# Finer splitting of x, parameter folding moved to GpSimd, and the rounded hidden activation written by ScalarE

A Trainium2 kernel in raw Bass, reviewed for correctness before it was run.

## The reference

~~~python
import numpy as np
import jax
import jax.numpy as jnp
def _softmax(x, axis=-1):
    return jax.nn.softmax(x, axis=axis)
def _gelu(x):
    return jax.nn.gelu(x, approximate=True)
def _silu(x):
    return jax.nn.silu(x)
def _sigmoid(x):
    return jax.nn.sigmoid(x)
def _layernorm(x, axis=-1, eps=1e-05):
    m = jnp.mean(x, axis=axis, keepdims=True)
    v = jnp.var(x, axis=axis, keepdims=True)
    return (x - m) / jnp.sqrt(v + eps)
def _scatter_add(tgt, idx, src, axis=0):
    return tgt.at[idx].add(src)
def _segment_sum(src, seg, n):
    return jax.ops.segment_sum(src, seg, n)
kernel_name = 'mk_rec_standalone_d1_rec_r8_40817f'
def setup_inputs(seed: int=0):
    np.random.seed(seed)
    _w = jnp.asarray
    def _rec_inputs():
        import jax
        import jax.numpy as jnp
        _rk = jax.random.key(seed)
        r_x = -7.10856e-05 + 0.999911 * jax.random.normal(jax.random.fold_in(_rk, 1), (2048, 512, 64), jnp.float32)
        return r_x
    r_x = _rec_inputs()
    def _L0_rec_setup():
        import jax, jax.numpy as jnp
        import numpy as np
        B, DIM, C = (256, 512, 64)
        INTER = DIM // 4
        EPS = 1e-05
        key = jax.random.key(seed)
        ks = jax.random.split(key, 14)
        def n(k, shape, scale=0.05):
            return jax.random.normal(k, shape, dtype=jnp.float32) * scale
        return {'x': jax.random.normal(ks[0], (B, DIM, C), dtype=jnp.float32), 'W1': n(ks[1], (C, INTER, DIM)), 'b1': n(ks[2], (C, INTER)), 'g1': 1.0 + n(ks[3], (C, INTER)), 'be1': n(ks[4], (C, INTER)), 'm1': n(ks[5], (C, INTER)), 'v1': jax.random.uniform(ks[6], (C, INTER), dtype=jnp.float32, minval=0.5, maxval=1.5), 'W2': n(ks[7], (C, DIM, INTER)), 'b2': n(ks[8], (C, DIM)), 'g2': 1.0 + n(ks[9], (C, DIM)), 'be2': n(ks[10], (C, DIM)), 'm2': n(ks[11], (C, DIM)), 'v2': jax.random.uniform(ks[12], (C, DIM), dtype=jnp.float32, minval=0.5, maxval=1.5)}
    _L0_rec_all = _L0_rec_setup()
    _L0_rec_in = {k: v for k, v in _L0_rec_all.items() if k in ('W1', 'b1', 'g1', 'be1', 'm1', 'v1', 'W2', 'b2', 'g2', 'be2', 'm2', 'v2')}
    del _L0_rec_all
    return {'r_x': r_x, 'L0_rec_W1': _L0_rec_in['W1'], 'L0_rec_b1': _L0_rec_in['b1'], 'L0_rec_g1': _L0_rec_in['g1'], 'L0_rec_be1': _L0_rec_in['be1'], 'L0_rec_m1': _L0_rec_in['m1'], 'L0_rec_v1': _L0_rec_in['v1'], 'L0_rec_W2': _L0_rec_in['W2'], 'L0_rec_b2': _L0_rec_in['b2'], 'L0_rec_g2': _L0_rec_in['g2'], 'L0_rec_be2': _L0_rec_in['be2'], 'L0_rec_m2': _L0_rec_in['m2'], 'L0_rec_v2': _L0_rec_in['v2']}
def reference(r_x, L0_rec_W1, L0_rec_b1, L0_rec_g1, L0_rec_be1, L0_rec_m1, L0_rec_v1, L0_rec_W2, L0_rec_b2, L0_rec_g2, L0_rec_be2, L0_rec_m2, L0_rec_v2):
    import jax
    import jax.numpy as jnp
    def _L0_rec_ref(x, W1, b1, g1, be1, m1, v1, W2, b2, g2, be2, m2, v2):
        import jax, jax.numpy as jnp
        import numpy as np
        B, DIM, C = (256, 512, 64)
        INTER = DIM // 4
        EPS = 1e-05
        h = jnp.einsum('bdc,cid->bci', x, W1) + b1[None]
        h = (h - m1[None]) * (g1[None] * jax.lax.rsqrt(v1 + EPS)[None]) + be1[None]
        h = jax.nn.relu(h)
        y = jnp.einsum('bci,cdi->bcd', h, W2) + b2[None]
        y = (y - m2[None]) * (g2[None] * jax.lax.rsqrt(v2 + EPS)[None]) + be2[None]
        w = jax.nn.sigmoid(jnp.transpose(y, (0, 2, 1)))
        return w
    y = _L0_rec_ref(r_x, L0_rec_W1, L0_rec_b1, L0_rec_g1, L0_rec_be1, L0_rec_m1, L0_rec_v1, L0_rec_W2, L0_rec_b2, L0_rec_g2, L0_rec_be2, L0_rec_m2, L0_rec_v2)
    return y
_drawn_inputs = setup_inputs
def setup_inputs(seed=0):
    import zlib
    import numpy as np
    out = dict(_drawn_inputs(seed))
    spreads = {}
    factors = {'L0_rec_b1': 5.655,
     'L0_rec_g1': 4.964,
     'L0_rec_be1': 5.901,
     'L0_rec_m1': 5.695,
     'L0_rec_g2': 200.0,
     'L0_rec_be2': 24.283,
     'L0_rec_v2': 21.806}
    for name, (base, spread) in spreads.items():
        noise = np.random.default_rng([zlib.crc32(name.encode()), seed]).standard_normal(out[name].shape)
        drawn = base * np.exp(spread * noise) if base else spread * noise
        out[name] = jnp.asarray(drawn.astype(out[name].dtype))
    for name, factor in factors.items():
        out[name] = (out[name] * factor).astype(out[name].dtype)
    return out
~~~

## The kernel before

This version passed the check below.

~~~python
from contextlib import ExitStack
import concourse.bass as bass
from concourse import mybir
P = 128
F32 = mybir.dt.float32
F32R = mybir.dt.float32r
ALU = mybir.AluOpType
ACT_FN = mybir.ActivationFunctionType
EPS = 1e-5
NB = 512
X_SLOTS = 4
H_SLOTS = 2
W_SLOTS = 2
CH_PER_BODY = 2
LOAD_LEAD = 6
SPLIT_LEAD = 3
HALVES = 1
DMA = 16
KINDS = 5
def build(nc, x, weights, params, out, channels, dim, inter, blocks):
    J = dim // P
    Q = blocks
    UNITS = channels * Q
    U_BODY = CH_PER_BODY * Q
    BODIES = channels // CH_PER_BODY
    FW = J * inter
    GROUPS = 1 + J
    assert inter == P and U_BODY % X_SLOTS == 0 and U_BODY % H_SLOTS == 0
    assert CH_PER_BODY == W_SLOTS and BODIES >= 3
    with ExitStack() as ctx:
        def sb(name, shape, dt=F32):
            return ctx.enter_context(nc.sbuf_tensor(name, shape, dt))
        def sem(name):
            return ctx.enter_context(nc.semaphore(name))
        x_raw = sb("x_raw", [P, X_SLOTS, J * NB])
        x_hi = sb("x_hi", [P, X_SLOTS, J * NB], F32R)
        x_lo = sb("x_lo", [P, X_SLOTS, J * NB], F32R)
        w_raw = sb("w_raw", [P, W_SLOTS, 2 * FW])
        w_hi = sb("w_hi", [P, W_SLOTS, 2 * FW], F32R)
        w_lo = sb("w_lo", [P, W_SLOTS, 2 * FW], F32R)
        h_raw = sb("h_raw", [P, H_SLOTS, NB])
        h_hi = sb("h_hi", [P, H_SLOTS, NB], F32R)
        h_lo = sb("h_lo", [P, H_SLOTS, NB], F32R)
        y_out = sb("y_out", [P, X_SLOTS, J * NB])
        par = sb("par", [P, KINDS, channels, GROUPS])
        veps = sb("veps", [P, channels, GROUPS])
        root = sb("root", [P, channels, GROUPS])
        rinv = sb("rinv", [P, channels, GROUPS])
        fix = sb("fix", [P, channels, GROUPS])
        norms = sb("norms", [P, channels, 2, GROUPS])
        norm_now = sb("norm_now", [P, W_SLOTS, 2, GROUPS])
        h_psum = ctx.enter_context(nc.psum_tensor("h_psum", [P, H_SLOTS, NB], F32))
        y_psum = ctx.enter_context(nc.psum_tensor("y_psum", [P, J, NB], F32))
        x_loaded = [sem(f"x_loaded{s}") for s in range(X_SLOTS)]
        w_loaded = [sem(f"w_loaded{s}") for s in range(W_SLOTS)]
        out_stored = [sem(f"out_stored{s}") for s in range(X_SLOTS)]
        par_loaded = sem("par_loaded")
        par_step = sem("par_step")
        root_done = sem("root_done")
        norms_set = sem("norms_set")
        w_hi_done = sem("w_hi_done")
        w_split = sem("w_split")
        x_hi_done = sem("x_hi_done")
        x_split = sem("x_split")
        h_hi_done = sem("h_hi_done")
        h_split = sem("h_split")
        layer1_done = sem("layer1_done")
        h_done = sem("h_done")
        layer2_done = sem("layer2_done")
        y_done = sem("y_done")
        block = ctx.enter_context(nc.Block())
        def bodies(engine, body):
            body(0, first=True)
            with engine.Fori(1, BODIES - 1) as g:
                body(g)
            body(BODIES - 1, last=True)
        @block.sync
        def _(sp):
            def load_weights(channel, slot):
                sp.dma_start(w_raw[:, slot, :], weights[channel, :, :]).then_inc(w_loaded[slot], DMA)
            def load_x(unit, slot):
                sp.dma_start(x_raw[:, slot, :], x[unit, :, :]).then_inc(x_loaded[slot], DMA)
            def body(g, first=False, last=False):
                for k in range(U_BODY):
                    if not (last and k + LOAD_LEAD >= U_BODY):
                        unit = U_BODY * g + k + LOAD_LEAD
                        sp.wait_ge(x_split, HALVES * (unit - X_SLOTS + 1))
                        load_x(unit, (k + LOAD_LEAD) % X_SLOTS)
                    if k % Q == 0 and not last:
                        slot = k // Q
                        sp.wait_ge(w_split, CH_PER_BODY * g + slot + 1)
                        load_weights(CH_PER_BODY * g + slot + W_SLOTS, slot)
                    unit, slot = U_BODY * g + k, k % X_SLOTS
                    if last and k == U_BODY - 1:
                        for j in range(J):
                            cols = slice(j * NB, (j + 1) * NB)
                            sp.wait_ge(y_done, J * unit + j + 1)
                            sp.dma_start(out[unit, :, cols], y_out[:, slot, cols])\
                                .then_inc(out_stored[slot], DMA)
                    else:
                        sp.wait_ge(y_done, J * (unit + 1))
                        sp.dma_start(out[unit, :, :], y_out[:, slot, :]).then_inc(out_stored[slot], DMA)
            load_weights(0, 0)
            load_x(0, 0)
            sp.dma_start(par[:, :, :, :], params).then_inc(par_loaded, DMA)
            load_x(1, 1)
            load_weights(1, 1)
            for u in range(2, LOAD_LEAD):
                if u >= X_SLOTS:
                    sp.wait_ge(x_split, HALVES * (u - X_SLOTS + 1))
                load_x(u, u % X_SLOTS)
            bodies(sp, body)
            for s in range(X_SLOTS):
                stores = UNITS // X_SLOTS + (J - 1 if s == X_SLOTS - 1 else 0)
                sp.wait_ge(out_stored[s], DMA * stores)
        @block.vector
        def _(dve):
            def split_weights(channel, slot, fill, free):
                dve.wait_ge(w_loaded[slot], DMA * fill)
                if free is not None:
                    dve.wait_ge(y_done, free)
                dve.tensor_copy(w_hi[:, slot, :], w_raw[:, slot, :]).then_inc(w_hi_done, 1)
                dve.wait_ge(w_hi_done, channel + 1)
                dve.tensor_tensor(w_lo[:, slot, :], w_raw[:, slot, :], w_hi[:, slot, :].bitcast(F32),
                                  ALU.subtract).then_inc(w_split, 1)
            def set_norm(channel, slot):
                dve.tensor_copy(norm_now[:, slot, :, :], norms[:, bass.ds(channel, 1), :, :])\
                   .then_inc(norms_set, 1)
            def split_x(unit, slot, fill, free):
                dve.wait_ge(x_loaded[slot], DMA * fill)
                if free is not None:
                    dve.wait_ge(layer1_done, free)
                for half in range(HALVES):
                    cols = slice(half * J * NB // HALVES, (half + 1) * J * NB // HALVES)
                    dve.tensor_copy(x_hi[:, slot, cols], x_raw[:, slot, cols]).then_inc(x_hi_done, 1)
                    dve.wait_ge(x_hi_done, HALVES * unit + half + 1)
                    dve.tensor_tensor(x_lo[:, slot, cols], x_raw[:, slot, cols],
                                      x_hi[:, slot, cols].bitcast(F32), ALU.subtract).then_inc(x_split, 1)
            def split_h(unit, slot, free):
                dve.wait_ge(h_done, unit + 1)
                if free is not None:
                    dve.wait_ge(layer2_done, free)
                dve.tensor_copy(h_hi[:, slot, :], h_raw[:, slot, :]).then_inc(h_hi_done, 1)
                dve.wait_ge(h_hi_done, unit + 1)
                dve.tensor_tensor(h_lo[:, slot, :], h_raw[:, slot, :], h_hi[:, slot, :].bitcast(F32),
                                  ALU.subtract).then_inc(h_split, 1)
            steps = [0]
            def step(instruction):
                steps[0] += 1
                instruction.then_inc(par_step, 1)
                dve.wait_ge(par_step, steps[0])
            def norm_parameters():
                b, gamma, beta, mean, var = (par[:, n, :, :] for n in range(KINDS))
                scale, bias = (norms[:, :, n, :] for n in range(2))
                dve.wait_ge(par_loaded, DMA)
                step(dve.tensor_scalar(veps[:, :, :], var, EPS, None, ALU.add))
                dve.wait_ge(root_done, 1)
                step(dve.reciprocal(rinv[:, :, :], root[:, :, :]))
                step(dve.tensor_tensor(fix[:, :, :], rinv[:, :, :], rinv[:, :, :], ALU.mult))
                step(dve.tensor_tensor(fix[:, :, :], fix[:, :, :], veps[:, :, :], ALU.mult))
                step(dve.tensor_scalar(fix[:, :, :], fix[:, :, :], -0.5, 1.5, ALU.mult, ALU.add))
                step(dve.tensor_tensor(rinv[:, :, :], rinv[:, :, :], fix[:, :, :], ALU.mult))
                step(dve.tensor_tensor(scale, gamma, rinv[:, :, :], ALU.mult))
                step(dve.tensor_tensor(bias, b, mean, ALU.subtract))
                step(dve.tensor_tensor(bias, bias, scale, ALU.mult))
                step(dve.tensor_tensor(bias, bias, beta, ALU.add))
            def body(g, first=False, last=False):
                for k in range(U_BODY):
                    if not (last and k + 1 == U_BODY):
                        unit, slot = U_BODY * g + k + 1, (k + 1) % H_SLOTS
                        split_h(unit, slot, None if first and k + 1 < H_SLOTS else J * (unit - H_SLOTS + 1))
                    n = k + SPLIT_LEAD
                    if last and n >= U_BODY - 1:
                        n -= 1
                    if not (last and (k == U_BODY - SPLIT_LEAD - 1 or n >= U_BODY)):
                        unit = U_BODY * g + n
                        split_x(unit, n % X_SLOTS, U_BODY // X_SLOTS * g + n // X_SLOTS + 1,
                                None if first and n < X_SLOTS else unit - X_SLOTS + 1)
                    if k % Q == 1 and not (last and k > Q):
                        n = k // Q + 1
                        slot = n % W_SLOTS
                        channel = CH_PER_BODY * g + n
                        split_weights(channel, slot, g + n // W_SLOTS + 1,
                                      None if first and n < W_SLOTS else J * Q * (channel - W_SLOTS + 1))
                        set_norm(channel, slot)
            split_weights(0, 0, 1, None)
            split_x(0, 0, 1, None)
            norm_parameters()
            set_norm(0, 0)
            split_x(1, 1, 1, None)
            split_h(0, 0, None)
            split_x(2, 2, 1, None)
            bodies(dve, body)
        @block.tensor
        def _(pe):
            def three_passes(acc, w, x_parts, first, last):
                (wh, wl), (xh, xl) = w, x_parts
                pe.matmul(acc, wh, xh, start=first, stop=False)
                pe.matmul(acc, wh, xl, start=False, stop=False)
                return pe.matmul(acc, wl, xh, start=False, stop=last)
            def layer1(unit, k, channel, w_slot, free):
                if k % Q == 0:
                    pe.wait_ge(w_split, channel + 1)
                if free is not None:
                    pe.wait_ge(h_done, free)
                for j in range(J):
                    if j % (J // HALVES) == 0:
                        pe.wait_ge(x_split, HALVES * unit + j // (J // HALVES) + 1)
                    cols, rows = slice(j * NB, (j + 1) * NB), slice(j * inter, (j + 1) * inter)
                    mm = three_passes(h_psum[:, k % H_SLOTS, :],
                                      (w_hi[:, w_slot, rows], w_lo[:, w_slot, rows]),
                                      (x_hi[:, k % X_SLOTS, cols], x_lo[:, k % X_SLOTS, cols]),
                                      j == 0, j == J - 1)
                mm.then_inc(layer1_done, 1)
            def layer2(unit, k, w_slot, first):
                pe.wait_ge(h_split, unit + 1)
                for j in range(J):
                    if not first:
                        pe.wait_ge(y_done, J * (unit - 1) + j + 1)
                    rows = slice(FW + j * P, FW + (j + 1) * P)
                    three_passes(y_psum[:, j, :],
                                 (w_hi[:, w_slot, rows], w_lo[:, w_slot, rows]),
                                 (h_hi[:, k % H_SLOTS, :], h_lo[:, k % H_SLOTS, :]),
                                 True, True).then_inc(layer2_done, 1)
            def body(g, first=False, last=False):
                for k in range(U_BODY):
                    n = k + 1
                    if not (last and n == U_BODY):
                        unit = U_BODY * g + n
                        layer1(unit, n, CH_PER_BODY * g + n // Q, n // Q % W_SLOTS,
                               None if first and n < H_SLOTS else unit - H_SLOTS + 1)
                    layer2(U_BODY * g + k, k, k // Q, first and k == 0)
            layer1(0, 0, 0, 0, None)
            bodies(pe, body)
        @block.scalar
        def _(act):
            def norm(group, w_slot):
                return dict(scale=norm_now[:, w_slot, 0, group:group + 1],
                            bias=norm_now[:, w_slot, 1, group:group + 1])
            def finish_h(unit, k, channel, free):
                slot, w_slot = k % H_SLOTS, k // Q % W_SLOTS
                if k % Q == 0:
                    act.wait_ge(norms_set, channel + 1)
                act.wait_ge(layer1_done, unit + 1)
                if free is not None:
                    act.wait_ge(h_split, free)
                act.activation(h_raw[:, slot, :], h_psum[:, slot, :], ACT_FN.Relu,
                               **norm(0, w_slot)).then_inc(h_done, 1)
            def finish_y(unit, k, stored):
                slot, w_slot = k % X_SLOTS, k // Q % W_SLOTS
                if stored is not None:
                    act.wait_ge(out_stored[slot], stored)
                for j in range(J):
                    act.wait_ge(layer2_done, J * unit + j + 1)
                    act.activation(y_out[:, slot, j * NB:(j + 1) * NB], y_psum[:, j, :], ACT_FN.Sigmoid,
                                   **norm(1 + j, w_slot)).then_inc(y_done, 1)
            def body(g, first=False, last=False):
                for k in range(U_BODY):
                    n = k + 1
                    if not (last and n == U_BODY):
                        unit = U_BODY * g + n
                        finish_h(unit, n, CH_PER_BODY * g + n // Q,
                                 None if first and n < H_SLOTS else unit - H_SLOTS + 1)
                    finish_y(U_BODY * g + k, k,
                             None if first and k < X_SLOTS else
                             DMA * (U_BODY // X_SLOTS * g + k // X_SLOTS))
            act.wait_ge(par_step, 1)
            act.activation(root[:, :, :], veps[:, :, :], ACT_FN.Sqrt).then_inc(root_done, 1)
            finish_h(0, 0, 0, None)
            bodies(act, body)
def kernel(r_x, **w):
    import numpy as np
    import concourse.bacc as bacc
    from concourse.bass_utils import run_bass_kernel_spmd
    L = {k[len("L0_rec_"):]: np.asarray(v) for k, v in w.items()}
    x = np.asarray(r_x)
    batch, dim, channels = x.shape
    inter = L["W1"].shape[1]
    J, Q = dim // P, batch // NB
    x_t = np.ascontiguousarray(x.reshape(Q, NB, P, J, channels).transpose(4, 0, 2, 3, 1))
    x_t = x_t.reshape(channels * Q, P, J * NB)
    w1 = L["W1"].reshape(channels, inter, P, J).transpose(0, 2, 3, 1).reshape(channels, P, J * inter)
    w2 = L["W2"].reshape(channels, P, J, inter).transpose(0, 3, 2, 1).reshape(channels, inter, J * P)
    weights = np.concatenate([w1, w2], axis=2)
    rows = []
    for kind in ("b", "g", "be", "m", "v"):
        first = L[kind + "1"].T[:, :, None]
        second = L[kind + "2"].reshape(channels, P, J).transpose(1, 0, 2)
        rows.append(np.concatenate([first, second], axis=2))
    params = np.stack(rows, axis=1)
    nc = bacc.Bacc("TRN2", target_bir_lowering=False, num_devices=1)
    arrays = {"x": x_t, "weights": np.ascontiguousarray(weights), "params": np.ascontiguousarray(params)}
    args = [nc.dram_tensor(n, a.shape, mybir.dt.from_np(a.dtype), kind="ExternalInput").ap()
            for n, a in arrays.items()]
    out = nc.dram_tensor("out", x_t.shape, F32, kind="ExternalOutput").ap()
    build(nc, *args, out, channels, dim, inter, Q)
    r = run_bass_kernel_spmd(nc, [arrays], core_ids=[0])
    y = np.asarray(r.results[0]["out"]).reshape(channels, Q, P, J, NB)
    return np.ascontiguousarray(y.transpose(1, 4, 2, 3, 0)).reshape(batch, dim, channels)
~~~

## The change

The change takes work off VectorE and lets TensorE start each unit sooner. Each x tile is split into its high and low float32r parts in two halves, so the first layer can begin on the first half. The batch-norm folding runs on GpSimd, with only the reciprocal left on VectorE. ScalarE evaluates the hidden ReLU twice from PSUM, once as float32 and once as float32r, so VectorE only has to subtract to get the low part.

~~~diff
--- before.py
+++ after.py
@@ -13,9 +13,9 @@
 W_SLOTS = 2
 CH_PER_BODY = 2
 LOAD_LEAD = 6
 SPLIT_LEAD = 3
-HALVES = 1
+HALVES = 2
 DMA = 16
 KINDS = 5
 def build(nc, x, weights, params, out, channels, dim, inter, blocks):
     J = dim // P
@@ -56,14 +56,15 @@
         out_stored = [sem(f"out_stored{s}") for s in range(X_SLOTS)]
         par_loaded = sem("par_loaded")
         par_step = sem("par_step")
         root_done = sem("root_done")
+        rinv_done = sem("rinv_done")
+        norms_done = sem("norms_done")
         norms_set = sem("norms_set")
         w_hi_done = sem("w_hi_done")
         w_split = sem("w_split")
         x_hi_done = sem("x_hi_done")
         x_split = sem("x_split")
-        h_hi_done = sem("h_hi_done")
         h_split = sem("h_split")
         layer1_done = sem("layer1_done")
         h_done = sem("h_done")
         layer2_done = sem("layer2_done")
@@ -100,10 +101,10 @@
                     else:
                         sp.wait_ge(y_done, J * (unit + 1))
                         sp.dma_start(out[unit, :, :], y_out[:, slot, :]).then_inc(out_stored[slot], DMA)
             load_weights(0, 0)
+            sp.dma_start(par[:, :, :, :], params).then_inc(par_loaded, DMA)
             load_x(0, 0)
-            sp.dma_start(par[:, :, :, :], params).then_inc(par_loaded, DMA)
             load_x(1, 1)
             load_weights(1, 1)
             for u in range(2, LOAD_LEAD):
                 if u >= X_SLOTS:
@@ -139,32 +140,10 @@
             def split_h(unit, slot, free):
                 dve.wait_ge(h_done, unit + 1)
                 if free is not None:
                     dve.wait_ge(layer2_done, free)
-                dve.tensor_copy(h_hi[:, slot, :], h_raw[:, slot, :]).then_inc(h_hi_done, 1)
-                dve.wait_ge(h_hi_done, unit + 1)
                 dve.tensor_tensor(h_lo[:, slot, :], h_raw[:, slot, :], h_hi[:, slot, :].bitcast(F32),
                                   ALU.subtract).then_inc(h_split, 1)
-            steps = [0]
-            def step(instruction):
-                steps[0] += 1
-                instruction.then_inc(par_step, 1)
-                dve.wait_ge(par_step, steps[0])
-            def norm_parameters():
-                b, gamma, beta, mean, var = (par[:, n, :, :] for n in range(KINDS))
-                scale, bias = (norms[:, :, n, :] for n in range(2))
-                dve.wait_ge(par_loaded, DMA)
-                step(dve.tensor_scalar(veps[:, :, :], var, EPS, None, ALU.add))
-                dve.wait_ge(root_done, 1)
-                step(dve.reciprocal(rinv[:, :, :], root[:, :, :]))
-                step(dve.tensor_tensor(fix[:, :, :], rinv[:, :, :], rinv[:, :, :], ALU.mult))
-                step(dve.tensor_tensor(fix[:, :, :], fix[:, :, :], veps[:, :, :], ALU.mult))
-                step(dve.tensor_scalar(fix[:, :, :], fix[:, :, :], -0.5, 1.5, ALU.mult, ALU.add))
-                step(dve.tensor_tensor(rinv[:, :, :], rinv[:, :, :], fix[:, :, :], ALU.mult))
-                step(dve.tensor_tensor(scale, gamma, rinv[:, :, :], ALU.mult))
-                step(dve.tensor_tensor(bias, b, mean, ALU.subtract))
-                step(dve.tensor_tensor(bias, bias, scale, ALU.mult))
-                step(dve.tensor_tensor(bias, bias, beta, ALU.add))
             def body(g, first=False, last=False):
                 for k in range(U_BODY):
                     if not (last and k + 1 == U_BODY):
                         unit, slot = U_BODY * g + k + 1, (k + 1) % H_SLOTS
@@ -183,15 +162,37 @@
                         split_weights(channel, slot, g + n // W_SLOTS + 1,
                                       None if first and n < W_SLOTS else J * Q * (channel - W_SLOTS + 1))
                         set_norm(channel, slot)
             split_weights(0, 0, 1, None)
+            dve.wait_ge(root_done, 1)
+            dve.reciprocal(rinv[:, :, :], root[:, :, :]).then_inc(rinv_done, 1)
             split_x(0, 0, 1, None)
-            norm_parameters()
+            split_x(1, 1, 1, None)
+            dve.wait_ge(norms_done, 1)
             set_norm(0, 0)
-            split_x(1, 1, 1, None)
             split_h(0, 0, None)
             split_x(2, 2, 1, None)
             bodies(dve, body)
+        @block.gpsimd
+        def _(pool):
+            b, gamma, beta, mean, var = (par[:, n, :, :] for n in range(KINDS))
+            scale, bias = (norms[:, :, n, :] for n in range(2))
+            steps = [0]
+            def step(instruction):
+                steps[0] += 1
+                instruction.then_inc(par_step, 1)
+                pool.wait_ge(par_step, steps[0])
+            pool.wait_ge(par_loaded, DMA)
+            step(pool.tensor_scalar(veps[:, :, :], var, EPS, None, ALU.add))
+            step(pool.tensor_tensor(bias, b, mean, ALU.subtract))
+            pool.wait_ge(rinv_done, 1)
+            step(pool.tensor_tensor(fix[:, :, :], rinv[:, :, :], rinv[:, :, :], ALU.mult))
+            step(pool.tensor_tensor(fix[:, :, :], fix[:, :, :], veps[:, :, :], ALU.mult))
+            step(pool.tensor_scalar(fix[:, :, :], fix[:, :, :], -0.5, 1.5, ALU.mult, ALU.add))
+            step(pool.tensor_tensor(fix[:, :, :], rinv[:, :, :], fix[:, :, :], ALU.mult))
+            step(pool.tensor_tensor(scale, gamma, fix[:, :, :], ALU.mult))
+            step(pool.tensor_tensor(bias, bias, scale, ALU.mult))
+            pool.tensor_tensor(bias, bias, beta, ALU.add).then_inc(norms_done, 1)
         @block.tensor
         def _(pe):
             def three_passes(acc, w, x_parts, first, last):
                 (wh, wl), (xh, xl) = w, x_parts
@@ -236,16 +237,19 @@
         def _(act):
             def norm(group, w_slot):
                 return dict(scale=norm_now[:, w_slot, 0, group:group + 1],
                             bias=norm_now[:, w_slot, 1, group:group + 1])
-            def finish_h(unit, k, channel, free):
+            def finish_h(unit, k, channel, free, used):
                 slot, w_slot = k % H_SLOTS, k // Q % W_SLOTS
                 if k % Q == 0:
                     act.wait_ge(norms_set, channel + 1)
                 act.wait_ge(layer1_done, unit + 1)
                 if free is not None:
                     act.wait_ge(h_split, free)
-                act.activation(h_raw[:, slot, :], h_psum[:, slot, :], ACT_FN.Relu,
+                if used is not None:
+                    act.wait_ge(layer2_done, used)
+                act.activation(h_raw[:, slot, :], h_psum[:, slot, :], ACT_FN.Relu, **norm(0, w_slot))
+                act.activation(h_hi[:, slot, :], h_psum[:, slot, :], ACT_FN.Relu,
                                **norm(0, w_slot)).then_inc(h_done, 1)
             def finish_y(unit, k, stored):
                 slot, w_slot = k % X_SLOTS, k // Q % W_SLOTS
                 if stored is not None:
@@ -258,16 +262,18 @@
                 for k in range(U_BODY):
                     n = k + 1
                     if not (last and n == U_BODY):
                         unit = U_BODY * g + n
+                        early = first and n < H_SLOTS
                         finish_h(unit, n, CH_PER_BODY * g + n // Q,
-                                 None if first and n < H_SLOTS else unit - H_SLOTS + 1)
+                                 None if early else unit - H_SLOTS + 1,
+                                 None if early else J * (unit - H_SLOTS + 1))
                     finish_y(U_BODY * g + k, k,
                              None if first and k < X_SLOTS else
                              DMA * (U_BODY // X_SLOTS * g + k // X_SLOTS))
             act.wait_ge(par_step, 1)
             act.activation(root[:, :, :], veps[:, :, :], ACT_FN.Sqrt).then_inc(root_done, 1)
-            finish_h(0, 0, 0, None)
+            finish_h(0, 0, 0, None, None)
             bodies(act, body)
 def kernel(r_x, **w):
     import numpy as np
     import concourse.bacc as bacc
~~~

## The check

The check is the build for the chip, then a run in the instruction-level simulator with its race detector on. The run must end, and the outputs must be finite and agree with the reference within bounds. The ways it can end:

A. it passes
B. a data race: two accesses to the same memory (SBUF, PSUM or DRAM) that nothing orders, a PSUM bank conflict among them
C. a semaphore race: a wait that different increments can meet, or an increment or clear that is not ordered with a wait and can change what the wait sees
D. deadlock or hang: instructions wait on each other for ever, whether the build finds the cycle, the simulator stops, or the run times out
E. NaN or inf turns up in an output or on the way
F. wrong values: finite, but they differ from the reference by more than the check allows
G. a read of memory that was never written or still holds another tile's data, or an access out of bounds
H. the build refuses the kernel: no space, an operand or instruction that the hardware rules do not allow, or a check of the builder such as low-precision accumulation
I. the chip stops the program with an error

## The review, before the run

Sizes: J = 4, Q = 4, U_BODY = 8, 32 bodies, 256 units.

**h_raw and h_hi, the riskiest area.** ScalarE now writes both, and only the second activation carries `.then_inc(h_done, 1)`. VectorE reads both after `dve.wait_ge(h_done, unit + 1)`. This needs the first activation to be complete when the second one is. The Trainium skill's PSUM page describes the ScalarE queue as strict FIFO with increments firing at completion. Neither activation reads the other's output. This place deserves the least trust, because it depends on the race detector crediting in-order completion on ScalarE.

- **h_hi reuse.** TensorE reads slot n%2 in layer 2 of unit n-2. The new wait is `layer2_done >= J * (unit - H_SLOTS + 1)` = 4(n-1), which covers units 0 to n-2. VectorE's read of the old h_hi and h_raw is covered by `act.wait_ge(h_split, free)` with free = n-1.
- **The new wait cannot block.** Before `finish_h(n)`, ScalarE has run `finish_y(n-2)`, which already waited for `layer2_done` 4(n-1).
- **h_hi to TensorE.** The order is ScalarE, h_done, VectorE, h_split, TensorE. It is transitive but complete.
- **h_psum.** TensorE refills a slot after `h_done >= unit - 1`, and that increment follows the second read. The two slots are separate 2 KiB banks, and y_psum takes four more, six of eight in all.

**HALVES = 2.** `x_split` and `x_hi_done` reach 2 per unit.

- TensorE waits for 2u+1 at j = 0 and 2u+2 at j = 2. Half 0 is columns 0 to 1023, which are exactly j = 0 and 1.
- SP reloads a slot after 2(unit-3), so both halves of unit-4 are split.
- Splits run in unit order: 0, 1, 2, then 8g+3 to 8g+10 per body. The last body does n = 3 to 6, skips k = 4, does n = 7 at k = 5, then stops. The totals therefore match the waits.
- The overwrite of x_hi and x_lo is held by `layer1_done >= unit-3`, which covers the slot's previous unit.

**Parameter chain.** The order is par DMA, Pool veps (par_step 1), ScalarE root, VectorE rinv, Pool fix/scale/bias, norms_done, then `set_norm(0, 0)`.

- Every Pool step but the last is followed by a wait on its own `par_step`. The last one increments norms_done. The skill's GPSIMD page asks for such waits only across Q7 cores, so this is more than that page asks for.
- Pool may raise par_step to 2 before ScalarE passes `wait_ge(par_step, 1)`. All increments come from one ordered engine and the threshold is a minimum, as with x_split before.
- The arithmetic is unchanged: rinv·(1.5 − 0.5·veps·rinv²), then (b − mean)·scale + beta. Only the destination moved, from rinv to fix.
- All operands are SBUF and fp32, so GpSimd touches no PSUM.

**Start-up deadlock.** VectorE waits for root_done before `split_x(0)`. That needs only the par DMA, Pool's first step and ScalarE, none of which needs x. Layer 1 of unit 0 needs x_split 2, given before the norms_done wait. `split_h(0)` needs norms_set 1, which precedes it. SP's preamble loads of units 4 and 5 need x_split 2 and 4, both reached before `split_h(0)`. No cycle appears.

**norm_now.** Slot reuse still follows `y_done >= 16·(channel-1)`, after all the activations that read it.

**Numerics.** The two activations take the same input, scale and bias, so h_hi is the float32r rounding of h_raw and `h_lo` takes up the remainder. This needs ScalarE to round to its float32r output dtype as VectorE's copy did. Without that, layer 2 would lose accuracy under the large g2 scale. The output is declared F32R, so the conversion should apply.

**Other.** `h_hi_done` has no remaining user. All `finish_h` calls pass five arguments. SBUF stays near 180 KiB per partition. No tile is read before a write.

Chances: A 85%, B 5%, C 1%, D 2%, E 1%, F 3%, G 0.5%, H 2%, I 0.5%.

Forecast: A

## The result

The version passed the check.

## Why

The simulator run with its race detector, and the comparison with the reference, both passed. What follows is what in the code accounts for that.

**One increment behind two activations.** `finish_h` writes `h_raw`, then `h_hi`, and only the second activation carries `.then_inc(h_done, 1)`. VectorE reads both buffers after `dve.wait_ge(h_done, unit + 1)`. TensorE refills the `h_psum` slot after waiting on `h_done`. Both waits need the first activation to be finished when the second is, and ScalarE runs them in program order. Had the increment stood on the first activation, VectorE could read `h_hi` before it was written, and TensorE could overwrite `h_psum` under the second read. That variant was not run.

**Reuse of h_hi.** For unit n the slot was last read by layer 2 of unit n-2. The new `act.wait_ge(layer2_done, used)` asks for 4(n-1), which counts units 0 to n-2. ScalarE has already passed the same threshold in `finish_y` of unit n-2, at j = 3: 4(n-2) + 4. So the new wait states the order where the buffer is written, but adds no blocking. Unit 1 skips it because its slot is fresh. The writer of `h_hi` moved from VectorE to ScalarE; VectorE keeps its own `layer2_done` wait for `h_lo`.

**Halved splits.** Every use of `x_split` and `x_hi_done` scales with `HALVES`. TensorE waits for 2u+1 before j = 0 and 2u+2 before j = 2, and half 0 is columns 0 to 1023, exactly j = 0 and 1. SP reloads `x_raw` for unit u after 2(u-3), both halves of unit u-4. A per-unit threshold there would let the load overwrite a tile still being split.

**Parameter folding.** `veps` is Pool's first step, so `act.wait_ge(par_step, 1)` on ScalarE means `veps` is written. Putting the bias subtraction first would have met that wait with `veps` unwritten. Each later step waits for its own increment, and the last instruction carries `norms_done`, after the waited `scale` step. `dve.wait_ge(norms_done, 1)` stands before the first `set_norm`, so it covers every later one too. The Newton step now ends in `fix`, and `scale` reads `fix`, so the refined value is the one used.

**Start-up.** VectorE blocks on `root_done` before `split_x(0, 0, 1, None)`. That needs only the parameter load, Pool's first step and ScalarE's square root, and none of those needs x. Both x splits come before the `norms_done` wait, so SP's preamble waits of 2 and 4 are met.

**Numbers.** `h_lo` is `h_raw` minus `h_hi`, written as float32r. The two activations share input, scale and bias, so that difference should be only the rounding of `h_hi`.

The pass does not show how the detector models completion on ScalarE. It does not show by itself that ScalarE rounds to float32r exactly as VectorE's copy did; it shows only that the final error stayed within bounds. Any gain in speed was not run.

## On a chip

The single `h_done` increment behind two ScalarE writes rests on the second completing after the first. The Trainium skill's PSUM page gives ScalarE a strict FIFO queue with increments at completion, but nothing shown measures this pair of writes on silicon. Nothing shown settles ScalarE's rounding into a float32r output on the chip either.

## The review in hindsight

The forecast was right. The deciding step was to trace the split buffers by writer: "ScalarE now writes both, and only the second activation" carries the increment, then to check each reader, the reuse of `h_hi`, and the refill of `h_psum` against counted thresholds. It also showed that the new wait cannot block, because `finish_y(n-2)` has already passed 4(n-1). The same step shows that wait to be redundant, which the review left unsaid.

The halved split counts, including the last body's skip at k = 4, and the start-up order were worked with numbers and hold.

One small weakness: "No tile is read before a write" stands as a bare claim. The `veps` read, where safety depends on `veps` being Pool's first step, did get its line: the review's chain lists "Pool veps (par_step 1)", and its remark that the threshold "is a minimum" explains why a count of 2 does no harm.

The rounding of `h_hi` was rightly left as an assumption: "the conversion should apply" was not provable from the code.

## What to carry to other kernels

When a buffer's writer moves to another engine, list its old readers again and find the wait on the new engine that covers them, counting the threshold for a general unit. When one increment stands for two instructions, check that the engine completes the two in order, that the increment sits on the later one, and that every reader of either output, and every overwriter of their shared input, is ordered after it, directly or through another wait. When a shared counter such as `par_step` is waited on by number, check that the instruction with that number is the one the waiter needs.
